# A change to a kernel

A Trainium2 kernel in Tile for eight cores. Each change is traced through the code before it is run; then its result is given, and at the end why.

## The inputs

From the reference program:

~~~python
kernel_name = 'mk_xattn_ffn_d1_seqx_r8_f7040b'
~~~

The reference program's inputs, by name, type and shape, before any split over the cores:

~~~text
x: bfloat16 [16, 128, 256]
ctx_2048: bfloat16 [16, 128, 256]
L0_xattn_Wq: bfloat16 [512, 256]
L0_xattn_Wk: bfloat16 [256, 64]
L0_xattn_Wv: bfloat16 [256, 64]
L0_xattn_Wsk: bfloat16 [256, 64]
L0_xattn_Wsv: bfloat16 [256, 64]
L0_xattn_Wo: bfloat16 [256, 256]
L0_ffn_w1: bfloat16 [1024, 256]
L0_ffn_w2: bfloat16 [256, 1024]
~~~

## The kernel

This version passes the check below.

~~~python
import ml_dtypes
import numpy as np
import concourse.bass as bass
import concourse.tile as tile
from concourse import mybir
ACT = mybir.ActivationFunctionType
ALU = mybir.AluOpType
ENG = mybir.EngineType
BF = mybir.dt.bfloat16
F16 = mybir.dt.float16
F32 = mybir.dt.float32
AX = mybir.AxisListType
EPS = 1e-5
MAGIC = 1536.0
NEG = -1.0e30
ALL = [list(range(8))]
def input_shard_spec():
    eight = ("core_a", "core_b", "hbm")
    return {
        "x": (eight, None, None),
        "ctx_2048": (eight, None, None),
        "L0_ffn_w1": (eight, None),
        "L0_ffn_w2": (None, eight),
    }
def _bias_table():
    kk = np.arange(32)[:, None]
    qq = np.arange(32)[None, :]
    def lane(delta, window):
        ok = (delta >= 0) & (delta < window)
        return delta, ok
    main = [lane(32 + qq - kk, 64), lane(32 + qq - kk, 32), lane(qq - kk, 64), lane(qq - kk, 32)]
    extra = [lane(qq - kk, 64), lane(qq - kk, 32), lane(64 + qq - kk, 64), lane(64 + qq - kk, 64)]
    out = np.zeros((128, 8, 2, 4, 32), np.float32)
    for h in range(32):
        slope = 2.0 ** (-8.0 * h / 32)
        for t, lanes in enumerate((main, extra)):
            for l, (delta, ok) in enumerate(lanes):
                out[32 * l : 32 * l + 32, h // 4, t, h % 4] = np.where(ok, -slope * delta, NEG)
    return out.reshape(128, 2048).astype(ml_dtypes.bfloat16)
def kernel(tc, ins, outs):
    nc = tc.nc
    out = outs[0]
    x, ctxt = ins["x"], ins["ctx_2048"]
    bias_d = nc.inline_tensor(_bias_table(), name="bias_tab")
    ident_d = nc.inline_tensor(np.eye(128, dtype=np.float32).astype(ml_dtypes.bfloat16), name="ident_tab")
    gm = np.zeros((128, 4), np.float32)
    for p in range(128):
        gm[p, (p % 32) // 8] = 1.0 / np.sqrt(8.0)
    gmask_d = nc.inline_tensor(gm, name="gmask_tab")
    with (
        tc.sbuf_pool(name="const", bufs=1) as cp,
        tc.sbuf_pool(name="work", bufs=2) as wp,
        tc.sbuf_pool(name="pexp", bufs=4) as pp,
        tc.psum_pool(name="psum", bufs=1) as ps_pool,
    ):
        def bank(shape, dtype, name, b):
            return ps_pool.tile(shape, dtype, name=name, offset=2048 * b)
        xs = cp.tile([128, 2, 256], BF, name="xs")
        cs = cp.tile([128, 2, 256], BF, name="cs")
        wq = cp.tile([128, 4, 256], BF, name="wq")
        wk = cp.tile([128, 2, 2, 64], BF, name="wk")
        wv = cp.tile([128, 2, 2, 64], BF, name="wv")
        wo = cp.tile([128, 2, 256], BF, name="wo")
        woc = cp.tile([128, 2, 257], BF, name="woc")
        ws = cp.tile([128, 2, 256], BF, name="ws")
        bt = cp.tile([128, 8, 2, 128], BF, name="bt")
        idb = cp.tile([128, 128], BF, name="idb")
        idh = cp.tile([128, 128], F16, name="idh")
        gmask = cp.tile([128, 4], F32, name="gmask")
        mhalf = cp.tile([128, 4], F32, name="mhalf")
        ones = cp.tile([128, 128], F32, name="ones")
        warm = cp.tile([128, 512], BF, name="warm")
        dummy = cp.tile([128, 1], F32, name="dummy")
        wkx = cp.tile([128, 2, 2, 8, 4, 8], BF, name="wkx")
        vt = [cp.tile([128, 6, 8, 9], BF, name=f"vt{b}") for b in range(2)]
        atc = cp.tile([128, 2, 2, 128], BF, name="atc")
        atx = [cp.tile([128, 2, 128], BF, name=f"atx{b}") for b in range(2)]
        kt = [cp.tile([128, 2, 4, 2, 32], BF, name=f"kt{b}") for b in range(2)]
        qb = [cp.tile([128, 2, 4, 128], BF, name=f"qb{b}") for b in range(2)]
        pv = [bank([128, 4, 128], F32, f"pv{i}", 6 + i) for i in range(2)]
        ss = cp.tile([128, 2], F32, name="ss")
        rs = cp.tile([128, 8, 2], F32, name="rs")
        wt_mine = cp.tile([128, 4, 128], BF, name="wt_mine")
        wt = cp.tile([128, 8, 4, 128], BF, name="wt")
        mine = [cp.tile([128, 256], BF, name=f"mine{b}") for b in range(2)]
        ev = [cp.tile([128, 8, 256], BF, name=f"ev{b}") for b in range(2)]
        irms = cp.tile([128, 2], F32, name="irms")
        rms = cp.tile([128, 2], F32, name="rms")
        V, S, G, T = nc.vector, nc.scalar, nc.gpsimd, nc.tensor
        with (
            tc.manual_schedule(engines={ENG.PE, ENG.Activation, ENG.DVE, ENG.Pool, ENG.SP}),
            tc.collective(
                replica_groups=ALL, shared_outs=[rs[:], wt[:], ev[0][:], ev[1][:]], sems=4
            ) as cc,
        ):
            sem_ss, sem_wt, sem_0, sem_1 = cc.sems
            btv = bias_d[:, :].rearrange("p (h t c) -> p h t c", h=8, t=2)
            nc.sync.dma_start(out=xs[:], in_=x.rearrange("b t d -> t b d"))
            S.dma_start(out=cs[:], in_=ctxt.rearrange("b t d -> t b d"))
            nc.sync.dma_start(out=idb[:], in_=ident_d[:, :])
            S.dma_start(out=wk[:, 0], in_=ins["L0_xattn_Wsk"].rearrange("(k p) c -> p k c", p=128))
            nc.sync.dma_start(out=wk[:, 1], in_=ins["L0_xattn_Wk"].rearrange("(k p) c -> p k c", p=128))
            nc.sync.dma_start(out=wq[:], in_=ins["L0_xattn_Wq"].rearrange("(k p) c -> p k c", p=128))
            nc.sync.dma_start(out=gmask[:], in_=gmask_d[:, :])
            nc.sync.dma_start(out=bt[:, 0:2], in_=btv[:, 0:2])
            nc.sync.dma_start(out=ws[:, 0], in_=ins["L0_ffn_w1"][:, :])
            nc.sync.dma_start(
                out=ws[:, 1].rearrange("p (k f) -> p k f", k=2),
                in_=ins["L0_ffn_w2"].rearrange("(k p) f -> p k f", p=128),
            )
            nc.sync.dma_start(out=wv[:, 0], in_=ins["L0_xattn_Wsv"].rearrange("(k p) c -> p k c", p=128))
            nc.sync.dma_start(out=wv[:, 1], in_=ins["L0_xattn_Wv"].rearrange("(k p) c -> p k c", p=128))
            nc.sync.dma_start(out=bt[:, 2:8], in_=btv[:, 2:8])
            nc.sync.dma_start(out=wo[:], in_=ins["L0_xattn_Wo"].rearrange("(k p) c -> p k c", p=128))
            V.memset(warm[:].bitcast(F32), 0.0)
            V.memset(dummy[:], 0.0)
            for b in range(2):
                V.memset(pv[b][:], 0.0)
            S.activation(out=dummy[:], in_=dummy[:], func=ACT.Exp)
            G.memset(mhalf[:, 0:2], -0.5)
            G.memset(mhalf[:, 2:4], 0.5)
            G.memset(ones[:], 1.0)
            for b in range(2):
                G.memset(vt[b][:], 0.0)
                G.memset(vt[b][:, 0:3, :, 8:9], 1.0)
                for ty, lanes in ((3, (0, 1)), (4, (3,)), (5, (2,))):
                    for l in lanes:
                        G.memset(vt[b][32 * l : 32 * l + 32, ty, :, 8:9], 1.0)
            def wake(n, bk):
                t = bank([128, 512], F32, f"wake{wake.n}", bk)
                wake.n += 1
                for _ in range(n):
                    T.matmul(t[:], warm[:, 0:128], warm[:], start=True, stop=True, skip_group_check=True)
            wake.n = 0
            wake(6, 2)
            mvs, ves, rstd, xn, xc = [], [], [], [], []
            for b in range(2):
                st = wp.tile([128, V.BN_STATS_DIM], F32, name=f"st{b}")
                mv = cp.tile([128, 3], F32, name=f"mv{b}")
                V.bn_stats(out=st[:], in_=xs[:, b])
                V.bn_aggr(out=mv[:, 0:2], in_=st[:])
                V.tensor_scalar(out=mv[:, 2:3], in0=mv[:, 1:2], scalar1=EPS, scalar2=None, op0=ALU.add)
                r = cp.tile([128, 1], F32, name=f"rstd{b}")
                G.tensor_tensor(out=r[:], in0=mv[:, 2:3], in1=mhalf[:, 0:1], op=ALU.pow)
                mvs.append(mv)
                rstd.append(r)
                xn.append(cp.tile([128, 256], BF, name=f"xn{b}"))
                xc.append(cp.tile([128, 256], F32, name=f"xc{b}"))
            def expand_k(s, eng):
                eng(
                    out=wkx[:, s].rearrange("p k h g d -> p (k h) g d"),
                    in_=wk[:, s].rearrange("p k (h d) -> p (k h) d", d=8).unsqueeze(2).broadcast_to([128, 16, 4, 8]),
                )
            expand_k(0, S.copy)
            expand_k(1, G.tensor_copy)
            tpc = bank([128, 4, 128], BF, "tpc", 4)
            for b in range(2):
                for c in range(2):
                    T.transpose(tpc[:, 2 * b + c], cs[:, b, c * 128 : c * 128 + 128], idb[:])
            S.copy(out=atc[:].rearrange("p b k t -> p (b k) t"), in_=tpc[:])
            wake(2, 2)
            def norm(b):
                V.tensor_scalar(
                    out=xn[b][:], in0=xs[:, b], scalar1=mvs[b][:, 0:1], scalar2=rstd[b][:, 0:1], op0=ALU.subtract, op1=ALU.mult
                )
                tp = bank([128, 2, 128], BF, f"tpx{b}", (5, 3)[b])
                for c in range(2):
                    T.transpose(tp[:, c], xn[b][:, c * 128 : c * 128 + 128], idb[:])
                V.tensor_copy(out=atx[b][:], in_=tp[:])
            def act(b, s, kc):
                return atc[:, b, kc] if s == 0 else atx[b][:, kc]
            kps, qps = {}, {}
            def proj_kq(b, ch):
                if b == 0 or ch == 0:
                    nch = 1 if b == 0 else 2
                    kt_ = bank([128, nch, 2, 128], F32, f"kp{b}{ch}", ((0, 4)[ch], 4)[b])
                    qt_ = bank([128, nch, 128], F32, f"qp{b}{ch}", ((1, 5)[ch], 5)[b])
                    for k in range(nch):
                        kps[b, ch + k] = kt_[:, k]
                        qps[b, ch + k] = qt_[:, k : k + 1]
                kp, qp = kps[b, ch], qps[b, ch]
                for s in range(2):
                    for kc in range(2):
                        T.matmul(
                            kp[:, s],
                            wkx[:, s, kc, 4 * ch : 4 * ch + 4].rearrange("p h g d -> p (h g d)"),
                            act(b, s, kc),
                            start=(kc == 0),
                            stop=(kc == 1),
                        )
                for kc in range(4):
                    T.matmul(
                        qp[:, 0], wq[:, kc, ch * 128 : ch * 128 + 128], act(b, kc // 2, kc % 2), start=(kc == 0), stop=(kc == 3)
                    )
            def evac_k(b, ch):
                S.copy(
                    out=kt[b][:, ch].rearrange("p c s k -> p s c k"),
                    in_=kps[b, ch].rearrange("p s (c k) -> p s c k", k=32),
                )
            def evac_q(b, ch):
                V.tensor_tensor(
                    out=qb[b][:, ch],
                    in0=qps[b, ch].broadcast_to([128, 4, 128]),
                    in1=gmask[:].unsqueeze(2).broadcast_to([128, 4, 128]),
                    op=ALU.mult,
                )
            vps = {}
            def proj_v(b):
                vps[b] = vp = bank([128, 4, 64], F32, f"vp{b}", 5 - b)
                for i in range(4):
                    lanes = ((0, i), (1, i), (0, i + 1), (1, i + 1)) if i < 3 else ((0, 0), (1, 0), (0, 1), (0, 0))
                    for kc in range(2):
                        for l, (s, c) in enumerate(lanes):
                            T.matmul(
                                vp[32 * l : 32 * l + 32, i],
                                act(b, s, kc)[:, 32 * c : 32 * c + 32],
                                wv[:, s, kc],
                                start=(kc == 0),
                                stop=(kc == 1),
                                tile_position=(0, 32 * l),
                                skip_group_check=True,
                            )
            def evac_v(b):
                vp = vps[b]
                V.tensor_copy(out=vt[b][:, 0:3, :, 0:8], in_=vp[:, 0:3].rearrange("p i (h d) -> p i h d", d=8))
                for ty, l, n in ((3, 0, 2), (4, 3, 1), (5, 2, 1)):
                    r = slice(32 * l, 32 * l + 32 * n)
                    V.tensor_copy(out=vt[b][r, ty, :, 0:8], in_=vp[r, 3].rearrange("p (h d) -> p h d", d=8))
            pes = {}
            def scores(u):
                b, ch, jp = u // 4, (u // 2) % 2, u % 2
                ps = bank([128, 2, 512], F32, f"sc{u}", (2, 0)[u % 2])
                for jj in range(2):
                    hk = ch * 4 + jp * 2 + jj
                    T.matmul(
                        ps[:, jj, 0:384], idb[:], bt[:, hk, 0:1].broadcast_to([128, 3, 128]),
                        start=True, stop=False, skip_group_check=True,
                    )
                    T.matmul(ps[:, jj, 384:512], idb[:], bt[:, hk, 1], start=False, stop=False, skip_group_check=True)
                for t in range(3):
                    for jj in range(2):
                        j = jp * 2 + jj
                        r = slice(32 * j, 32 * j + 32)
                        i = t + 1
                        T.matmul(
                            ps[:, jj, 128 * t : 128 * t + 128],
                            kt[b][r, ch, t : t + 2].rearrange("p c s k -> p (c s k)"),
                            qb[b][r, ch, :, 32 * i : 32 * i + 32],
                            start=False, stop=False, skip_group_check=True, tile_position=(32 * j, 0),
                        )
                for l, m, c, i in ((0, 2, 0, 0), (2, 1, 1, 3), (3, 1, 0, 2)):
                    for jj in range(2):
                        j = jp * 2 + jj
                        r = slice(32 * j, 32 * j + 32)
                        T.matmul(
                            ps[32 * l : 32 * l + 32 * m, jj, 384:512],
                            kt[b][r, ch, c, 0:m].rearrange("p s k -> p (s k)"),
                            qb[b][r, ch, :, 32 * i : 32 * i + 32],
                            start=False, stop=True, skip_group_check=True, tile_position=(32 * j, 32 * l),
                        )
                pe = pp.tile([128, 2, 4, 128], BF, name="pe")
                S.activation(
                    out=pe[:].rearrange("p a b c -> p (a b c)"), in_=ps[:].rearrange("p a b -> p (a b)"), func=ACT.Exp
                )
                pes[u] = pe
            def values(u0):
                b, ch = u0 // 4, (u0 // 2) % 2
                pvt = pv[ch]
                for t in range(6):
                    i = (1, 2, 3, 0, 2, 3)[t]
                    for j in range(4):
                        T.matmul(
                            pvt[32 * j : 32 * j + 9, i],
                            vt[b][:, t, ch * 4 + j],
                            pes[u0 + j // 2][:, j % 2, min(t, 3)],
                            start=(t == 0), stop=(t == 5), skip_group_check=True, tile_position=(0, 32 * j),
                        )
            ots = {}
            def finish_heads(b, ch):
                tq = wp.tile([128, 16, 32], F32, name="tq")
                V.transpose(out=tq[:].rearrange("p a b -> p (a b)"), in_=pv[ch][:].rearrange("p a b -> p (a b)"))
                rc = wp.tile([128, 16, 1], F32, name="rc")
                V.reciprocal(out=rc[:], in_=tq[:, :, 8:9])
                on = wp.tile([128, 16, 8], BF, name="on")
                V.tensor_tensor(out=on[:], in0=tq[:, :, 0:8], in1=rc[:].broadcast_to([128, 16, 8]), op=ALU.mult)
                ot = wp.tile([128, 128], BF, name=f"ot{ch}")
                V.transpose(out=ot[:], in_=on[:].rearrange("p a b -> p (a b)"))
                ots[b, ch] = ot
            def weights_sumsq():
                sq = wp.tile([128, 256], BF, name="sq")
                for w in range(2):
                    S.activation(out=sq[:], in_=ws[:, w], func=ACT.Square, accum_out=ss[:, w : w + 1])
                inc = cc.remote_dma_broadcast_einops(rs[:], ss[:], remote_sem=sem_ss, repeat="R p f -> S p R f")
                cc.wait_inc(sem_ss, inc, acquire=[rs[:]])
            ms = cp.tile([128, 2], F32, name="ms")
            def weights_scale():
                tot = wp.tile([128, 2], F32, name="tot")
                V.tensor_reduce(out=tot[:], in_=rs[:].rearrange("p r w -> p w r"), axis=AX.X, op=ALU.add)
                tp = bank([128, 2], F32, "wtot", 4)
                T.matmul(tp[:], ones[:], tot[:], start=True, stop=True)
                V.tensor_scalar(out=ms[:], in0=tp[:], scalar1=1.0 / (1024 * 256), scalar2=EPS, op0=ALU.mult, op1=ALU.max)
                G.tensor_tensor(out=rms[:], in0=ms[:], in1=mhalf[:, 0:2], op=ALU.pow)
            wf = cp.tile([128, 4, 128], F16, name="wf")
            def weights_quant():
                for w in range(2):
                    G.tensor_scalar(
                        out=wf[:, 2 * w : 2 * w + 2].rearrange("p a b -> p (a b)"), in0=ws[:, w],
                        scalar1=rms[:, w : w + 1], scalar2=MAGIC, op0=ALU.mult, op1=ALU.add,
                    )
                G.tensor_tensor(out=irms[:], in0=ms[:], in1=mhalf[:, 2:4], op=ALU.pow)
            def weights_share():
                tp = bank([128, 4, 128], F16, "wtr", 4)
                for c in range(4):
                    T.transpose(tp[:, c], wf[:, c], idh[:])
                wc = wp.tile([128, 4, 128], F16, name="wc")
                V.tensor_scalar(out=wc[:], in0=tp[:], scalar1=MAGIC + 1.0, scalar2=MAGIC - 1.0, op0=ALU.min, op1=ALU.max)
                V.tensor_scalar(out=wt_mine[:], in0=wc[:], scalar1=-MAGIC, scalar2=None, op0=ALU.add)
                inc = cc.remote_dma_broadcast_einops(
                    wt[:].rearrange("p r c f -> p r (c f)"), wt_mine[:].rearrange("p c f -> p (c f)"),
                    remote_sem=sem_wt, repeat="R p f -> S p R f",
                )
                cc.wait_inc(sem_wt, inc, acquire=[wt[:]])
            def center_wo():
                wsum = wp.tile([128, 2], F32, name="wsum")
                V.tensor_reduce(out=wsum[:], in_=wo[:], axis=AX.X, op=ALU.add)
                wneg = wp.tile([128, 2], F32, name="wneg")
                G.tensor_scalar(out=wneg[:], in0=wsum[:], scalar1=-1.0 / 256.0, scalar2=0.0, op0=ALU.mult, op1=ALU.add)
                for c in range(2):
                    G.tensor_scalar(
                        out=woc[:, c, 0:256], in0=wo[:, c], scalar1=wneg[:, c : c + 1], scalar2=1.0, op0=ALU.add, op1=ALU.mult
                    )
                    G.tensor_scalar(
                        out=woc[:, c, 256:257], in0=wneg[:, c : c + 1], scalar1=-1.0, scalar2=0.0, op0=ALU.mult, op1=ALU.add
                    )
            def center_x():
                for b in range(2):
                    nm = wp.tile([128, 1], F32, name="nm")
                    G.tensor_scalar(out=nm[:], in0=mvs[b][:, 0:1], scalar1=-1.0, scalar2=0.0, op0=ALU.mult, op1=ALU.add)
                    G.tensor_scalar(out=xc[b][:], in0=xs[:, b], scalar1=nm[:], scalar2=1.0, op0=ALU.add, op1=ALU.mult)
            st = [dict(), dict()]
            def ffn_a(b, bk):
                yp = bank([128, 257], F32, f"yp{b}", bk[0])
                for ch in range(2):
                    T.matmul(yp[:], ots[b, ch][:], woc[:, ch], start=(ch == 0), stop=(ch == 1))
                c = wp.tile([128, 256], F32, name="cx")
                sc = wp.tile([128, 4], F32, name="scal")
                V.tensor_tensor(out=c[:], in0=yp[:, 0:256], in1=xc[b][:], op=ALU.add)
                V.tensor_reduce(out=sc[:, 0:1], in_=c[:], axis=AX.X, op=ALU.max, apply_absolute_value=True)
                V.tensor_scalar(
                    out=sc[:, 1:2], in0=sc[:, 0:1], scalar1=float(EPS * np.sqrt(EPS)), scalar2=1.0 / 127.0, op0=ALU.max, op1=ALU.mult
                )
                V.reciprocal(out=sc[:, 2:3], in_=sc[:, 1:2])
                uq = wp.tile([128, 256], F16, name="uq")
                V.tensor_scalar(out=uq[:], in0=c[:], scalar1=sc[:, 2:3], scalar2=MAGIC, op0=ALU.mult, op1=ALU.add)
                tp = bank([128, 2, 128], F16, f"tpu{b}", bk[1])
                for k in range(2):
                    T.transpose(tp[:, k], uq[:, k * 128 : k * 128 + 128], idh[:])
                stt = wp.tile([128, V.BN_STATS_DIM], F32, name="stf")
                mv = wp.tile([128, 2], F32, name="mvf")
                V.bn_stats(out=stt[:], in_=c[:])
                V.bn_aggr(out=mv[:], in_=stt[:])
                m1 = wp.tile([128, 1], F32, name="m1")
                V.tensor_tensor(out=m1[:], in0=yp[:, 256:257], in1=mvs[b][:, 0:1], op=ALU.add)
                hs = wp.tile([128, 4], F32, name="hs")
                G.tensor_tensor(out=hs[:, 0:1], in0=sc[:, 1:2], in1=irms[:, 0:1], op=ALU.mult)
                G.tensor_scalar(out=hs[:, 1:2], in0=mv[:, 1:2], scalar1=EPS, scalar2=1.0, op0=ALU.add, op1=ALU.mult)
                G.tensor_tensor(out=hs[:, 2:3], in0=hs[:, 1:2], in1=mhalf[:, 0:1], op=ALU.pow)
                G.tensor_tensor(out=hs[:, 3:4], in0=hs[:, 0:1], in1=hs[:, 2:3], op=ALU.mult)
                x1 = wp.tile([128, 256], F32, name="x1")
                G.tensor_scalar(out=x1[:], in0=c[:], scalar1=m1[:], scalar2=1.0, op0=ALU.add, op1=ALU.mult)
                st[b].update(x1=x1, hs=hs, tp=tp)
            def ffn_b(b, bk, eng):
                uqt = wp.tile([128, 2, 128], BF, name="uqt")
                if eng is V:
                    V.tensor_scalar(out=uqt[:], in0=st[b]["tp"][:], scalar1=-MAGIC, scalar2=None, op0=ALU.add)
                else:
                    S.activation(out=uqt[:], in_=st[b]["tp"][:], func=ACT.Copy, bias=-MAGIC)
                st[b]["hp"] = []
                for hf in range(2):
                    hp = bank([128, 512], F32, f"hp{b}{hf}", bk[hf])
                    for c in range(2):
                        T.matmul(hp[:], uqt[:, c], wt[:, 4 * hf : 4 * hf + 4, c], start=(c == 0), stop=(c == 1))
                    st[b]["hp"].append(hp)
            def gelu(b):
                hg = wp.tile([128, 1024], F32, name="hg")
                for hf in range(2):
                    S.activation(
                        out=hg[:, 512 * hf : 512 * hf + 512], in_=st[b]["hp"][hf][:], func=ACT.Gelu, scale=st[b]["hs"][:, 3:4]
                    )
                st[b]["hg"] = hg
            def absmax(b, fused):
                hg = st[b]["hg"]
                hm = wp.tile([128, 3], F32, name="hm")
                s2 = wp.tile([128, 3], F32, name="s2")
                if fused:
                    jk = wp.tile([128, 512], F32, name="jk")
                    V.tensor_tensor_reduce(
                        out=jk[:], in0=hg[:, 0:512], in1=hg[:, 512:1024], scale=1.0, scalar=EPS,
                        op0=ALU.abs_max, op1=ALU.max, accum_out=hm[:, 2:3],
                    )
                else:
                    for hf in range(2):
                        V.tensor_reduce(
                            out=hm[:, hf : hf + 1], in_=hg[:, 512 * hf : 512 * hf + 512], axis=AX.X, op=ALU.max,
                            apply_absolute_value=True,
                        )
                    V.tensor_scalar(out=hm[:, 2:3], in0=hm[:, 0:1], scalar1=hm[:, 1:2], scalar2=EPS, op0=ALU.max, op1=ALU.max)
                V.tensor_scalar(out=s2[:, 0:1], in0=hm[:, 2:3], scalar1=1.0 / 127.0, scalar2=None, op0=ALU.mult)
                V.reciprocal(out=s2[:, 1:2], in_=s2[:, 0:1])
                st[b]["s2"] = s2
            def requant(b, bk, parts):
                hg, s2 = st[b]["hg"], st[b]["s2"]
                hq = wp.tile([128, 1024], F16, name="hq")
                for eng, lo, hi in parts:
                    if eng is S:
                        S.activation(out=hq[:, lo:hi], in_=hg[:, lo:hi], func=ACT.Copy, scale=s2[:, 1:2], bias=MAGIC)
                    else:
                        eng.tensor_scalar(
                            out=hq[:, lo:hi], in0=hg[:, lo:hi], scalar1=s2[:, 1:2], scalar2=MAGIC, op0=ALU.mult, op1=ALU.add
                        )
                G.tensor_tensor(out=s2[:, 2:3], in0=s2[:, 0:1], in1=irms[:, 1:2], op=ALU.mult)
                tps = []
                for hf in range(2):
                    tp = bank([128, 4, 128], F16, f"tph{b}{hf}", bk[hf])
                    for f in range(4):
                        T.transpose(tp[:, f], hq[:, (4 * hf + f) * 128 : (4 * hf + f) * 128 + 128], idh[:])
                    tps.append(tp)
                st[b]["tps"] = tps
            def hq_evac(b, engs):
                st[b]["hqt"] = hqt = wp.tile([128, 8, 128], BF, name="hqt")
                for hf in range(2):
                    if engs[hf] is V:
                        V.tensor_scalar(
                            out=hqt[:, 4 * hf : 4 * hf + 4], in0=st[b]["tps"][hf][:], scalar1=-MAGIC, scalar2=None, op0=ALU.add
                        )
                    else:
                        S.activation(out=hqt[:, 4 * hf : 4 * hf + 4], in_=st[b]["tps"][hf][:], func=ACT.Copy, bias=-MAGIC)
            def ffn_c(b, bk):
                st[b]["fp"] = fp = bank([128, 256], F32, f"fp{b}", bk)
                for f in range(8):
                    T.matmul(fp[:], st[b]["hqt"][:, f], wt[:, f, 2:4], start=(f == 0), stop=(f == 7))
            def result(b):
                V.scalar_tensor_tensor(
                    out=mine[b][:], in0=st[b]["fp"][:], scalar=st[b]["s2"][:, 2:3], in1=st[b]["x1"][:], op0=ALU.mult, op1=ALU.add
                )
            ov = out.rearrange("(r b) t d -> b t r d", r=8)
            def send(b):
                sem = (sem_0, sem_1)[b]
                inc = cc.remote_dma_broadcast_einops(ev[b][:], mine[b][:], remote_sem=sem, repeat="R p f -> S p R f")
                cc.wait_inc(sem, inc, acquire=[ev[b][:]])
                nc.sync.dma_start(out=ov[b], in_=ev[b][:])
            norm(0)
            proj_kq(0, 0)
            norm(1)
            evac_k(0, 0)
            evac_q(0, 0)
            proj_kq(0, 1)
            evac_k(0, 1)
            evac_q(0, 1)
            wake(1, 2)
            weights_sumsq()
            scores(0)
            proj_kq(1, 0)
            proj_kq(1, 1)
            evac_k(1, 0)
            evac_k(1, 1)
            scores(1)
            evac_q(1, 0)
            evac_q(1, 1)
            G.tensor_copy(out=idh[:], in_=idb[:])
            proj_v(0)
            proj_v(1)
            evac_v(0)
            scores(2)
            values(0)
            evac_v(1)
            scores(3)
            weights_scale()
            weights_quant()
            finish_heads(0, 0)
            scores(4)
            center_wo()
            weights_share()
            values(2)
            center_x()
            scores(5)
            finish_heads(0, 1)
            scores(6)
            values(4)
            ffn_a(0, (4, 5))
            finish_heads(1, 0)
            scores(7)
            ffn_b(0, (4, 5), V)
            values(6)
            gelu(0)
            finish_heads(1, 1)
            ffn_a(1, (0, 1))
            wake(2, 3)
            absmax(0, False)
            requant(0, (4, 5), ((G, 0, 512), (G, 512, 1024)))
            ffn_b(1, (2, 3), S)
            gelu(1)
            hq_evac(0, (S, S))
            ffn_c(0, 6)
            absmax(1, False)
            requant(1, (0, 1), ((V, 0, 512), (S, 512, 1024)))
            result(0)
            send(0)
            hq_evac(1, (V, S))
            ffn_c(1, 7)
            result(1)
            send(1)
~~~

## The check

Each version is built for the chip and then run in the instruction-level simulator with its race detector on. The run must end, and the outputs must be finite and agree with the reference within bounds. A version can fail by a data race, a semaphore race, a deadlock, NaN or inf, wrong values, a read of memory that it has not written, or a refusal by the build. The simulator fills memory that was never written with NaN and refuses most reads of bytes that still belong to an earlier tile. Tile gives a tile its slot at its first write; tiles of one tag take their slots in the order in which the code first writes them, while other ready work may be reordered; a deadlock over slots is found when the kernel is built.

## Change 1, to the kernel above

~~~diff
--- before.py
+++ after.py
@@ -30,13 +30,14 @@
         return delta, ok
     main = [lane(32 + qq - kk, 64), lane(32 + qq - kk, 32), lane(qq - kk, 64), lane(qq - kk, 32)]
     extra = [lane(qq - kk, 64), lane(qq - kk, 32), lane(64 + qq - kk, 64), lane(64 + qq - kk, 64)]
-    out = np.zeros((128, 8, 2, 4, 32), np.float32)
+    out = np.zeros((128, 8, 3, 4, 32), np.float32)
     for h in range(32):
         slope = 2.0 ** (-8.0 * h / 32)
-        for t, lanes in enumerate((main, extra)):
+        for t, lanes in enumerate((main, main, extra)):
             for l, (delta, ok) in enumerate(lanes):
-                out[32 * l : 32 * l + 32, h // 4, t, h % 4] = np.where(ok, -slope * delta, NEG)
-    return out.reshape(128, 2048).astype(ml_dtypes.bfloat16)
+                r = 32 * ((l + (h // 4) % 2) % 4)
+                out[r : r + 32, h // 4, t, h % 4] = np.where(ok, -slope * delta, NEG)
+    return out.reshape(128, 3072).astype(ml_dtypes.bfloat16)
 def kernel(tc, ins, outs):
     nc = tc.nc
     out = outs[0]
@@ -63,7 +64,7 @@
         wo = cp.tile([128, 2, 256], BF, name="wo")
         woc = cp.tile([128, 2, 257], BF, name="woc")
         ws = cp.tile([128, 2, 256], BF, name="ws")
-        bt = cp.tile([128, 8, 2, 128], BF, name="bt")
+        bt = cp.tile([128, 8, 3, 128], BF, name="bt")
         idb = cp.tile([128, 128], BF, name="idb")
         idh = cp.tile([128, 128], F16, name="idh")
         gmask = cp.tile([128, 4], F32, name="gmask")
@@ -94,7 +95,7 @@
             ) as cc,
         ):
             sem_ss, sem_wt, sem_0, sem_1 = cc.sems
-            btv = bias_d[:, :].rearrange("p (h t c) -> p h t c", h=8, t=2)
+            btv = bias_d[:, :].rearrange("p (h t c) -> p h t c", h=8, t=3)
             nc.sync.dma_start(out=xs[:], in_=x.rearrange("b t d -> t b d"))
             S.dma_start(out=cs[:], in_=ctxt.rearrange("b t d -> t b d"))
             nc.sync.dma_start(out=idb[:], in_=ident_d[:, :])
@@ -120,12 +121,19 @@
             G.memset(mhalf[:, 0:2], -0.5)
             G.memset(mhalf[:, 2:4], 0.5)
             G.memset(ones[:], 1.0)
-            for b in range(2):
+            def init_v(b):
                 G.memset(vt[b][:], 0.0)
                 G.memset(vt[b][:, 0:3, :, 8:9], 1.0)
                 for ty, lanes in ((3, (0, 1)), (4, (3,)), (5, (2,))):
                     for l in lanes:
                         G.memset(vt[b][32 * l : 32 * l + 32, ty, :, 8:9], 1.0)
+            init_v(0)
+            def expand_k(s, eng):
+                eng(
+                    out=wkx[:, s].rearrange("p k h g d -> p (k h) g d"),
+                    in_=wk[:, s].rearrange("p k (h d) -> p (k h) d", d=8).unsqueeze(2).broadcast_to([128, 16, 4, 8]),
+                )
+            expand_k(0, S.copy)
             def wake(n, bk):
                 t = bank([128, 512], F32, f"wake{wake.n}", bk)
                 wake.n += 1
@@ -146,19 +154,15 @@
                 rstd.append(r)
                 xn.append(cp.tile([128, 256], BF, name=f"xn{b}"))
                 xc.append(cp.tile([128, 256], F32, name=f"xc{b}"))
-            def expand_k(s, eng):
-                eng(
-                    out=wkx[:, s].rearrange("p k h g d -> p (k h) g d"),
-                    in_=wk[:, s].rearrange("p k (h d) -> p (k h) d", d=8).unsqueeze(2).broadcast_to([128, 16, 4, 8]),
-                )
-            expand_k(0, S.copy)
-            expand_k(1, G.tensor_copy)
+                if b == 0:
+                    expand_k(1, G.tensor_copy)
+            init_v(1)
             tpc = bank([128, 4, 128], BF, "tpc", 4)
             for b in range(2):
                 for c in range(2):
                     T.transpose(tpc[:, 2 * b + c], cs[:, b, c * 128 : c * 128 + 128], idb[:])
             S.copy(out=atc[:].rearrange("p b k t -> p (b k) t"), in_=tpc[:])
-            wake(2, 2)
+            wake(1, 2)
             def norm(b):
                 V.tensor_scalar(
                     out=xn[b][:], in0=xs[:, b], scalar1=mvs[b][:, 0:1], scalar2=rstd[b][:, 0:1], op0=ALU.subtract, op1=ALU.mult
@@ -232,11 +236,25 @@
                 ps = bank([128, 2, 512], F32, f"sc{u}", (2, 0)[u % 2])
                 for jj in range(2):
                     hk = ch * 4 + jp * 2 + jj
-                    T.matmul(
-                        ps[:, jj, 0:384], idb[:], bt[:, hk, 0:1].broadcast_to([128, 3, 128]),
-                        start=True, stop=False, skip_group_check=True,
-                    )
-                    T.matmul(ps[:, jj, 384:512], idb[:], bt[:, hk, 1], start=False, stop=False, skip_group_check=True)
+                    for l in range(4):
+                        k = 32 * ((l + jj) % 4)
+                        src = bt[k : k + 32, hk]
+                        T.matmul(
+                            ps[32 * l : 32 * l + 32, jj],
+                            idb[k : k + 32, k : k + 32],
+                            bass.AP(src.tensor, src.offset, [src.ap[0], [128, 2], [128, 2], [1, 128]]),
+                            start=True, stop=False, skip_group_check=True, tile_position=(k, 32 * l),
+                        )
+                for l, c, sr, i in ((0, 0, 0, 0), (1, 0, 1, 0), (2, 1, 0, 3), (3, 0, 0, 2)):
+                    for jj in range(2):
+                        j = jp * 2 + jj
+                        r = slice(32 * j, 32 * j + 32)
+                        T.matmul(
+                            ps[32 * l : 32 * l + 32, jj, 384:512],
+                            kt[b][r, ch, c, sr],
+                            qb[b][r, ch, :, 32 * i : 32 * i + 32],
+                            start=False, stop=False, skip_group_check=True, tile_position=(32 * j, 32 * l),
+                        )
                 for t in range(3):
                     for jj in range(2):
                         j = jp * 2 + jj
@@ -246,17 +264,7 @@
                             ps[:, jj, 128 * t : 128 * t + 128],
                             kt[b][r, ch, t : t + 2].rearrange("p c s k -> p (c s k)"),
                             qb[b][r, ch, :, 32 * i : 32 * i + 32],
-                            start=False, stop=False, skip_group_check=True, tile_position=(32 * j, 0),
-                        )
-                for l, m, c, i in ((0, 2, 0, 0), (2, 1, 1, 3), (3, 1, 0, 2)):
-                    for jj in range(2):
-                        j = jp * 2 + jj
-                        r = slice(32 * j, 32 * j + 32)
-                        T.matmul(
-                            ps[32 * l : 32 * l + 32 * m, jj, 384:512],
-                            kt[b][r, ch, c, 0:m].rearrange("p s k -> p (s k)"),
-                            qb[b][r, ch, :, 32 * i : 32 * i + 32],
-                            start=False, stop=True, skip_group_check=True, tile_position=(32 * j, 32 * l),
+                            start=False, stop=True, skip_group_check=True, tile_position=(32 * j, 0),
                         )
                 pe = pp.tile([128, 2, 4, 128], BF, name="pe")
                 S.activation(
@@ -355,16 +363,15 @@
                 tp = bank([128, 2, 128], F16, f"tpu{b}", bk[1])
                 for k in range(2):
                     T.transpose(tp[:, k], uq[:, k * 128 : k * 128 + 128], idh[:])
-                stt = wp.tile([128, V.BN_STATS_DIM], F32, name="stf")
-                mv = wp.tile([128, 2], F32, name="mvf")
-                V.bn_stats(out=stt[:], in_=c[:])
-                V.bn_aggr(out=mv[:], in_=stt[:])
+                vs = wp.tile([128, 1], F32, name="vs")
+                jk = wp.tile([128, 256], BF, name="jkv")
+                S.activation(out=jk[:], in_=c[:], func=ACT.Square, accum_out=vs[:])
                 m1 = wp.tile([128, 1], F32, name="m1")
                 V.tensor_tensor(out=m1[:], in0=yp[:, 256:257], in1=mvs[b][:, 0:1], op=ALU.add)
                 hs = wp.tile([128, 4], F32, name="hs")
+                G.tensor_scalar(out=hs[:, 1:2], in0=vs[:], scalar1=1.0 / 256.0, scalar2=EPS, op0=ALU.mult, op1=ALU.add)
+                G.tensor_tensor(out=hs[:, 2:3], in0=hs[:, 1:2], in1=mhalf[:, 0:1], op=ALU.pow)
                 G.tensor_tensor(out=hs[:, 0:1], in0=sc[:, 1:2], in1=irms[:, 0:1], op=ALU.mult)
-                G.tensor_scalar(out=hs[:, 1:2], in0=mv[:, 1:2], scalar1=EPS, scalar2=1.0, op0=ALU.add, op1=ALU.mult)
-                G.tensor_tensor(out=hs[:, 2:3], in0=hs[:, 1:2], in1=mhalf[:, 0:1], op=ALU.pow)
                 G.tensor_tensor(out=hs[:, 3:4], in0=hs[:, 0:1], in1=hs[:, 2:3], op=ALU.mult)
                 x1 = wp.tile([128, 256], F32, name="x1")
                 G.tensor_scalar(out=x1[:], in0=c[:], scalar1=m1[:], scalar2=1.0, op0=ALU.add, op1=ALU.mult)
@@ -457,7 +464,6 @@
             proj_kq(0, 1)
             evac_k(0, 1)
             evac_q(0, 1)
-            wake(1, 2)
             weights_sumsq()
             scores(0)
             proj_kq(1, 0)
@@ -494,13 +500,15 @@
             values(6)
             gelu(0)
             finish_heads(1, 1)
+            wake(2, 0)
             ffn_a(1, (0, 1))
-            wake(2, 3)
+            wake(1, 2)
+            ffn_b(1, (2, 3), S)
             absmax(0, False)
             requant(0, (4, 5), ((G, 0, 512), (G, 512, 1024)))
-            ffn_b(1, (2, 3), S)
             gelu(1)
             hq_evac(0, (S, S))
+            wake(1, 2)
             ffn_c(0, 6)
             absmax(1, False)
             requant(1, (0, 1), ((V, 0, 512), (S, 512, 1024)))
~~~

### Trace

1. The hunks in order.
- `_bias_table`: the array becomes (128, 8, 3, 4, 32), types (main, main, extra), with row blocks rotated by `(h // 4) % 2`, flattened to 3072.
- `bt` becomes [128, 8, 3, 128], and `btv` uses t=3.
- The `vt` memsets become `init_v`. `expand_k(0)` moves up on ScalarE, `expand_k(1)` follows the b=0 pow on GpSimd, and `init_v(1)` comes after both pows.
- `wake(2, 2)` becomes `wake(1, 2)`, and the `wake(1, 2)` before `weights_sumsq` goes.
- `scores`: the bias is written by 32×32 tiles, the extra lanes come before the main loop, and the `stop` flags swap.
- `ffn_a`: bn_stats/bn_aggr are replaced by a ScalarE Square with `accum_out=vs`; tags `vs` and `jkv` are new.
- Tail: `wake(2, 0)`, `wake(1, 2)`, `ffn_b(1)` moved before `absmax(0)`, and another `wake(1, 2)` before `ffn_c(0, 6)`.

2. Table. 8·3·4·32 = 3072 matches the reshape and h=8, t=3, c=128. For head group hk = h//4, lane l sits in row block (l + hk%2)%4. `hk = ch * 4 + jp * 2 + jj` gives hk%2 = jj. The reader takes `k = 32 * ((l + jj) % 4)`: for jj=0, l=0 it is 0; for jj=1, l=2 it is 96; for jj=1, l=3 it is 0. Table and reader agree. The DMAs over `bt[:, 0:2]` and `bt[:, 2:8]` together cover all of it.

3. Hand-built pattern. `src = bt[k : k + 32, hk]` has 384 contiguous elements per partition. `[128, 2], [128, 2], [1, 128]` visits block a+b: 0, 1, 1, 2, so main, main, main, extra. The largest offset is 128+128+127 = 383, inside the slice. The Trainium skill says partitions come from dim 0 alone and that it must step one row; `src.ap[0]` is that dim, and the later steps stay in the row. 512 moving columns fill the 2 KiB bank of `ps[..., jj]`, within the limit.

4. Does the 32×32 identity select properly? The stationary `idb[k : k + 32, k : k + 32]` is diagonal, so output partition 32l+m receives bt row k+m. `tile_position=(k, 32 * l)` matches the operand start k and output start 32l, both multiples of 32. It is a legal bf16 operand.

5. PSUM bits. Each bias matmul has `start=True` and writes one quadrant of bank jj, all 512 columns. The zero region is that bank × that quadrant, so the start of l=1 does not clear l=0. Bank jj+1 is separate. Each bank × quadrant has exactly one start per unit, before any accumulating matmul. Later matmuls find set bits and add.

6. Extra lanes. The old triples were (0, m=2, c=0, i=0), (2, 1, 1, 3), (3, 1, 0, 2). The new ones are lane 0: c0 s0 i0; lane 1: c0 s1 i0; lane 2: c1 s0 i3; lane 3: c0 s0 i2. They are identical, with m=2 split by s. `kt[b][r, ch, c, sr]` is [32, 32] and the output is [32, 128]. Columns 384:512 are disjoint from the main 0:384, so the order change does not alter sums.
The extra lanes no longer carry stop=True, and the main loop now does. The skill states that last_mm has no observable effect; `skip_group_check=True` stays on every matmul here. The exp read covers 1024 written columns.

7. Do row tiles collide? For bank 0 the bias comes from rows 0, 32, 64, 96 into quadrants 0 to 3, all distinct. Then an extra lane writes bank jj, quadrant l, from row 32(2jp+jj), while the bias of that quadrant came from row 32((l+jj)%4). For jp=1, jj=0, l=0 that is row 64 after row 0, in one bank × quadrant and one tiling mode. The skill reports that two TensorE writes from different row tiles of one tiling mode into one bank × quadrant can raise PSUM_COLLISION.
Between the two writes stand seven other bias matmuls of 512 columns: b0 q1..q3, then b1 q0..q3. The eight bias positions (k, 32l) are all distinct, so overlap in the array is conceivable, and no semaphore lies between the matmuls because they share a queue. The skill also states that matmuls start and complete in program order and PSUM writes land in issue order. Values are therefore ordered; the exposure is a concurrent access between row tiles. This question stays open: it is a possible bank conflict if the check models TensorE's concurrent row tiles, and harmless if it treats that queue as ordered.

8. Startup order. `expand_k(0)` on ScalarE follows the DMA of `wk[:, 0]` and the warm-up Exp; `wkx` and `wk` exist by then. On GpSimd the pow of b=0 waits for VectorE's `mv0`, then `expand_k(1)` reads `wk[:, 1]`. VectorE needs nothing from GpSimd before `norm(0)`. `init_v(1)` is still coded before `evac_v(1)`, so `vt[1]` is zeroed before it is overwritten. `values(4)` is the first reader of `vt[1]`.

9. `ffn_a` variance. `c` is yp + xc, with both `woc` and `xc` centred, so its mean is near zero. sum(c²)/256 + EPS then equals variance + EPS up to bf16 rounding of `woc`, a tiny squared mean. `vs` is fp32 and written by `accum_out` before GpSimd reads it; the junk output `jk` alone is bf16. hs[:, 1], [:, 2], [:, 0], [:, 3] are each written before use. Tags `vs` and `jkv` have two uses and two slots.

10. New ScalarE dependency. Square(0) sits between exp(6) and exp(7) and waits for c0. c0 needs `yp0`, which TensorE issues after `values(4)`, and that needs exps 4 and 5 only. No circle. Square(1) follows `gelu(0)`, waits for c1, which needs `values(6)` and exps 6 and 7, all earlier.

11. Tail banks. `wake(2, 0)` takes bank 0 after sc7, whose exp precedes `values(6)`. yp1 then takes bank 0 on the same engine. `wake(1, 2)` takes bank 2 after sc6, then hp10 takes it. `ffn_b(1, (2, 3), S)` needs tpu1, written in `ffn_a(1)`, and its ScalarE copy comes after `gelu(0)` and Square(1).
The final `wake(1, 2)` replaces hp10 and must wait for `gelu(1)`, which ScalarE runs before `hq_evac(0)`. `gelu(1)` needs hs1, computed on GpSimd before `requant(0)`. TensorE reaches that wake after the transposes of `requant(0)`, which need GpSimd's hq only. No cycle. `tph0` in banks 4 and 5 waits for `gelu(0)`, which is earlier. `ffn_c(0, 6)` waits for hqt as before.

12. Weighing. Table rotation, access pattern, accumulation bits, lanes, variance, slots and bank hand-offs all close. The riskiest new access is the extra-lane write into a bank × quadrant whose bias came from another row tile (step 7). Its data order is closed by program-order completion on TensorE, but its concurrency is not closed by any wait. A pass is forecast, with a PSUM bank conflict as the main alternative.

Verdict before the run: it passes the check (chance of passing: 62 in 100).

### Result

The version failed with a data race.

~~~text
concourse.bass_interp.WorkerRaceCondition: Worker process crashed during simulation: 1 (exit code 1), 2 (exit code 1), 3 (exit code 1), 4 (exit code 1), 5 (exit code 1), 6 (exit code 1), 7 (exit code 1), 8 (exit code 1)
Worker 1 raised bass_rust.PsumBankConflict: PSUM bank conflict (core 0): PE WRITE(sc0_259) and the earlier PE WRITE(sc0_259) both use PSUM bank 2, partitions 32-63, and nothing orders them: the earlier instruction is PE instruction #66 and engine PE is only synchronized with PE instructions through #46. PSUM collision: two Tensor Engine matmuls from different row tiles (stationary operands at SBUF partitions 32 and 0, tiling mode 32x32) write the same PSUM bank quadrant (partitions 32-63 and 32-63) without ordering. The PE array runs different row tiles of one tiling mode concurrently; on trn2 [cut]
Prior Instruction I-261 :  PE Matmult out=[dt.float32@sc0_259_set+32768:[[1024, 32], [1, 512]]] in=[dt.bfloat16@bt_114_set+98304:[[3072, 32], [128, 2], [1, 256]], dt.bfloat16@idb_115_set+4128:[[128, 32], [1, 32]]] start_tensor_calc=True stop_tensor_calc=False tile_size=(32, 32) tile_position=(32, 32) ldweights=False  layer=timed_kernel
Current Instruction I-270 :  PE Matmult out=[dt.float32@sc0_259_set+33152:[[1024, 32], [1, 128]]] in=[dt.bfloat16@qb0_130_set:[[1024, 32], [128, 4], [1, 32]], dt.bfloat16@kt0_128_set+32:[[512, 32], [1, 32]]] start_tensor_calc=False stop_tensor_calc=False tile_size=(32, 32) tile_position=(0, 32) ldweights=False  layer=timed_kernel
Prior Instruction Traceback:
File "kernel.py", line 468, in kernel
scores(0)
File "kernel.py", line 242, in scores
T.matmul(
~~~

## Trying a fix

Step 7 found it. Prior I-261, PE #66: bias, jj=0, l=1, row tile 32. Current I-270: extra lane l=1, offset 33152 = 32·1024+384, row tile 0. Both hit bank 2, partitions 32-63, mode 32x32. A 128-row bias tile leaves one row tile per mode.

~~~diff
--- before.py
+++ after.py
@@ -239,10 +239,10 @@
                     for l in range(4):
                         k = 32 * ((l + jj) % 4)
-                        src = bt[k : k + 32, hk]
+                        src = bt[:, hk]
                         T.matmul(
                             ps[32 * l : 32 * l + 32, jj],
-                            idb[k : k + 32, k : k + 32],
+                            idb[:, k : k + 32],
                             bass.AP(src.tensor, src.offset, [src.ap[0], [128, 2], [128, 2], [1, 128]]),
-                            start=True, stop=False, skip_group_check=True, tile_position=(k, 32 * l),
+                            start=True, stop=False, skip_group_check=True, tile_position=(0, 32 * l),
                         )
                 for l, c, sr, i in ((0, 0, 0, 0), (1, 0, 1, 0), (2, 1, 0, 3), (3, 0, 0, 2)):
~~~

The columns `idb[:, k : k + 32]` still select bias rows k to k+31, and the other products are zero. Every bias write has row position 0 in mode 128x32, as in `values`. Extra and main lanes keep row 32j throughout bank jj. The main risk is that the detector objects to the switch from 128x32 to 32x32; the old kernel's 128x128 bias before row tiles makes that unlikely. No space is added, but later changed lines have not yet been exercised. Chance of passing: 82 in 100.

The patched version passed the check.

The run confirms that 128-row bias tiles before the 32x32 lanes leave nothing for the detector to report, so the fault is cured; the patched version was not run on a chip. The column tiles, the extra type and the fused pattern stay. The spread of the bias over four row tiles is given up. The table's rotation stays but serves no purpose now. The other hunks passed only together.

## Why change 1 failed

The deciding rule is on the Trainium skill's PSUM page and in the message: different row tiles of one tiling mode run concurrently and must not write one bank quadrant unordered. Before the change the bias used all 128 rows, so within the small-tile modes each bank saw only row `32 * j` in a unit. That a mode change orders the writes is inferred from the message's "one tiling mode" and the pass.

A chip would be exposed too: the skill measured error 1004 at four or more columns, and these write 512 and 128. This kernel's timing there is not run.

The trace in hindsight. Step 7 had the mechanism and the right skill sentence, then left it open as "harmless if it treats that queue as ordered", and step 12 forecast a pass. It took "matmuls start and complete in program order" as nearly enough. The same PSUM page puts synchronization between row tiles on software and reports the collision as measured between two TensorE writes, so queue order could not close it. Step 7's "Values are therefore ordered" and step 12's "Its data order is closed by program-order completion on TensorE" are false for the same reason.

Its example, jp=1, jj=0, l=0, is a true mismatch but not the first. In unit 0, l=0 agrees for both jj, and l=1, jj=0 already fails. Six of the eight lane matmuls in every unit meet a bias from a different row, so running unit 0 by hand would have shown the forbidden pair.

Step 6 compared the lanes with the old triples only for sums, not for the rows of the bias beneath them.

To carry over. When matmuls are split into row tiles, list for each PSUM bank and quadrant the row of every writer of the same tiling mode. Two different rows with nothing that orders them, such as a wait, are a fault, even on one TensorE queue.
